# A change to a kernel

A Trainium2 kernel in raw Bass for eight cores. Each change is traced through the code before it is run; then its result is given, and at the end why.

## The inputs

The reference program's inputs, by name, type and shape, before any split over the cores:

~~~text
L0_attn_a_x: float32 [8, 2048, 1024]
L0_attn_a_Wq: float32 [1024, 1024]
L0_attn_a_Wk: float32 [1024, 1024]
L0_attn_a_Wv: float32 [1024, 1024]
L0_attn_b_norm1_w: float32 [1024]
L0_attn_b_Wq: float32 [1024, 1024]
L0_attn_b_Wk: float32 [1024, 1024]
L0_attn_b_Wv: float32 [1024, 1024]
L0_attn_b_beta_w: float32 [1024, 1]
L0_attn_b_beta_b: float32 [1]
L0_attn_b_Wo: float32 [1024, 1024]
L0_attn_b_alpha_logit: float32 [1024]
L0_attn_b_norm2_w: float32 [1024]
L0_attn_b_w_gate: float32 [1024, 2048]
L0_attn_b_w_up: float32 [1024, 2048]
L0_attn_b_w_down: float32 [2048, 1024]
L0_ffn_w_router: float32 [1024]
L0_ffn_W1: float32 [1024, 4096]
L0_ffn_b1: float32 [4096]
L0_ffn_W2: float32 [4096, 1024]
L0_ffn_b2: float32 [1024]
~~~

## The kernel

This version passes the check below. Parts that the changes do not touch are left out, as marked.

~~~python
import numpy as np
import ml_dtypes
from contextlib import ExitStack
import concourse.bass as bass
import concourse.mybir as mybir
from concourse.bass_utils import run_bass_kernel_spmd
F32 = mybir.dt.float32
BF16 = mybir.dt.bfloat16
I32 = mybir.dt.int32
AF = mybir.ActivationFunctionType
ALU = mybir.AluOpType
AX = mybir.AxisListType.X
BF = ml_dtypes.bfloat16
P = 128
B = 8
T = 2048
D = 1024
# ... lines 18 to 21 left out
NT = T // P
ND = D // P
# ... lines 24 to 26 left out
NGRP = 2 * NT
# ... lines 28 to 36 left out
    ii = np.arange(P)[None, :]
# ... lines 38 to 51 left out
SIGNALS = [
# ... lines 53 to 55 left out
    [('a_wk', 16), ('ab_wv_ld', 16), ('ab_wu0', 16)],
# ... lines 57 to 71 left out
    [('a_ownln', 16), ('ab_kev', 32)],
    [('a_owntr', 16), ('ab_dgmm', 4)],
    [('a_ownev', 16), ('ab_ssv', 1)],
    [('a_qmm', 16), ('ab_P0', 1)],
    [('a_qev', 16), ('ab_wos', 1)],
    [('a_stat', 32), ('ab_pmm', 64)],
    [('a_coef', 32), ('ab_pev', 64)],
    [('a_diag', 112), ('ab_invT', 4)],
    [('a_ymm', 64), ('ab_invTe', 4)],
    [('a_z', 16)],
    [('a_ysum', 16), ('ab_invA', 24)],
    [('a_ytr', 16), ('ab_invAe', 24)],
    [('a_yev', 16), ('ab_invC', 24)],
    [('a_mmm', 8), ('ab_invCe', 24)],
    [('a_scan', 8), ('ab_MT', 1)],
# ... lines 87 to 95 stand in the diff
    [('ab_wmm1', 16)],
    [('ab_wev0', 16)],
    [('ab_wev1', 16)],
    [('ab_umm0', 16)],
    [('ab_umm1', 16)],
    [('ab_uev0', 16)],
    [('ab_uev1', 16)],
    [('ab_omm', 16)],
    [('ab_oev', 16)],
    [('ab_xl', 16)],
    [('ab_xin0', 32)],
# ... lines 107 to 160 left out
    [('v0_ldw1', 64), ('v1_ldw1', 64)],
    [('v0_ldw2', 64), ('v1_ldw2', 64)],
# ... lines 163 to 175 left out
def build_nc():
    consts = build_consts()
    nc = bass.Bass('TRN2', target_bir_lowering=False)
    x_all = nc.dram_tensor('x_all', [B, T, D], F32, kind='ExternalInput').ap()
    wD = {}
    for nm, shape in [('aWq', [D, D]), ('aWk', [D, D]), ('aWv', [D, D]), ('f_router', [1, D]), ('fW1', [D, FF]), ('fb1', [P, FF // P]), ('fW2', [FF, D]), ('fb2', [1, D]), ('b_n1', [P, D // P]), ('bWq', [D, D]), ('bWk', [D, D]), ('bWv', [D, D]), ('b_betaw', [P, D // P]), ('b_betab', [1, 1]), ('bWo', [D, D]), ('b_alpha', [P, D // P]), ('b_n2', [P, D // P]), ('b_gate', [D, HID]), ('b_up', [D, HID]), ('b_down', [HID, D])]:
        wD[nm] = nc.dram_tensor(nm, shape, F32, kind='ExternalInput').ap()
    cD = {}
    for nm, arr in consts.items():
        dt = BF16 if arr.dtype == BF else F32
        cD[nm] = nc.dram_tensor('c_' + nm, list(arr.shape), dt, kind='ExternalInput').ap()
# ... lines 187 to 192 left out
    with es:
        b = Mem(nc, es)
        emit(b, consts, cD, wD, x_all, out, sel_dram, upd_dram, y_dram)
    return nc
def emit(b, consts, cD, wD, x_all, out, sel_dram, upd_dram, y_dram):
# ... lines 198 to 206 left out
    def sem(name):
        return handles[name]
    def at(name, count):
        return bases[name] + count
# ... lines 211 to 215 left out
    x_tok = b.sb('x_tok', (P, NT * D), F32)
# ... lines 217 to 221 left out
    ag2 = b.sb('st_ag2', (P, 2 * NT), F32)
# ... lines 223 to 242 left out
    bn12 = mv[:, 0:12 * NT]
# ... lines 244 to 246 left out
    def at_kib(name, shape, dtype, kib):
        return nc.alloc_sbuf_tensor_at(name, list(shape), dtype, offset=arena + int(kib * 1024))
    xfm16 = at_kib('xln_fm', (P, ND * T), BF16, 34)
    wg_buf = at_kib('wg_buf', (P, ND * D), BF16, 66)
    xb16 = at_kib('gate_prod', (P, 8192), BF16, 82)
    wu_buf = at_kib('wu_buf', (P, ND * D), BF16, 16)
    wd_buf = at_kib('wd_buf', (P, ND * D), BF16, 0)
    dot_scr = at_kib('dot_scr', (P, 2 * D), BF16, 116)
    m_rot = [at_kib('m_rot0', (P, D), BF16, 32), at_kib('m_rot1', (P, D), BF16, 134.25)]
    dot_scrs = [[dot_scr[:, 0:D], dot_scr[:, D:2 * D]], [m_rot[0][:, :], m_rot[1][:, :]]]
    r_bcs = [at_kib('r_bc', (P, D), F32, 120), at_kib('r_bc1', (P, D), F32, 130.25)]
    b2_bcs = [at_kib('b2_bc', (P, D), F32, 124), at_kib('b2_bc1', (P, D), F32, 84)]
    bwk = at_kib('bwk', (P, ND * D), BF16, 100)
    bwv = at_kib('bwv', (P, ND * D), BF16, 116)
    MOD_AT = [dict(xn=0, acc=0, sel_fm=34, w1=50, sel_tok=66, h1q=66, w2=84, sdg=100, cmp=108),
              dict(xn=34, acc=34, sel_fm=0, w1=98, sel_tok=66.25, h1q=66.25, w2=114, sdg=16, cmp=24)]
    MOD_SHAPE = dict(xn=((P, NT * SELW), BF16), acc=((P, 8 * D), F32), sel_fm=((P, ND * D), BF16), w1=((P, ND * D), BF16),
                     sel_tok=((P, 8 * SELW), BF16), h1q=((P, 8 * D), BF16), w2=((P, ND * D), BF16), sdg=((P, T), F32), cmp=((P, 2 * T), BF16))
    mod_buf = [{nm: at_kib(f'm{inv}_{nm}', MOD_SHAPE[nm][0], MOD_SHAPE[nm][1], kib) for nm, kib in MOD_AT[inv].items()} for inv in range(2)]
# ... lines 266 to 271 left out
    def center_router(v, r_bc):
        v.tensor_reduce(out=m_red[:, 0:1], in_=r_bc[:, :], axis=AX, op=ALU.add)
        v.drain()
        v.tensor_scalar(out=m_red[:, 0:1], in0=m_red[:, 0:1], scalar1=-1.0 / D, scalar2=None, op0=ALU.mult)
        v.drain()
        v.tensor_scalar(out=r_bc[:, :], in0=r_bc[:, :], scalar1=m_red[:, 0:1], scalar2=None, op0=ALU.add)
        v.drain()
    def router_dot_tile(v, inv, tt, i):
        v.scalar_tensor_tensor(out=dot_scrs[inv][i % 2], in0=x_tok[:, tt * D:(tt + 1) * D], scalar=1.0, in1=r_bcs[inv][:, :],
                               op0=ALU.mult, op1=ALU.mult, accum_out=m_dot[:, tt:tt + 1])
        if i % 2 == 1:
            v.drain()
    def emit_attn_a():
# ... lines 285 to 294 stand in the diff
        ownfm = at_kib('ownfm', (P, D), BF16, 118)
        y16 = at_kib('y16', (P, D), BF16, 120)
        scr_v = at_kib('scr_v', (P, 2 * D), BF16, 122)
        diag = at_kib('diag', (P, B * P), F32, 126)
        scr_s = at_kib('scr_s', (P, 3 * D), BF16, 130)
        wvs_col = yag[:, 0:ND]
        wvs_mean = yag[:, ND:ND + 1]
        es_ps = ExitStack()
        yps = [es_ps.enter_context(nc.psum_tensor(f'yps{i}', [P, D], F32)) for i in range(2)]
        qps = es_ps.enter_context(nc.psum_tensor('qps', [P, D], F32))
        trq = es_ps.enter_context(nc.psum_tensor('trq', [P, D], BF16))
# ... lines 306 to 316 left out
        def z_of(tt):
            return x_tok[:, (NT - 2 + tt % 2) * D:(NT - 1 + tt % 2) * D]
        def diag_no(n):
            return n // B * NPE + n % B + 1
        def ymm_no(u):
            return u // 4 * 4 + u % 4 + 1
# ... lines 323 to 325 left out
        def attn_a_sync(s):
            s.dma_start(out=upd_dram.ap()[0:1, :], in_=cD['zrow']).then_inc(sem('zrow'), 16)
            for h in range(4):
                s.dma_start(out=wv32[:, 2 * h * D:2 * (h + 1) * D].rearrange('p (k n) -> p k n', k=2),
                            in_=wD['aWv'].rearrange('(k p) n -> p k n', p=P)[:, 2 * h:2 * h + 2, :]).then_inc(sem(f'a_wv{h}'), 16)
            s.wait_ge(sem('a_wv2'), at('a_wv2', 16))
            for u in range(NUNIT):
                if u >= NSLOT:
                    old = u - NSLOT
                    s.wait_ge(sem('a_ymm'), at('a_ymm', ymm_no(old)))
                    if old % 4 == 3:
                        s.wait_ge(sem('a_z'), at('a_z', old // 4 + 1))
                    if old % 4 == 0:
                        s.wait_ge(sem('a_ownln'), at('a_ownln', old // 4 + 1))
                tt, bi = u // 4, 2 * (u % 4)
# ... lines 341 to 346 stand in the diff
            g.reg_mov(bc2_reg, T - 1)
            g.reg_mov(bcz_reg, T // 2)
            for nm in consts:
                g.dma_start(out=cS[nm][:, :], in_=cD[nm]).then_inc(sem('ld_c'), 16)
            g.wait_ge(sem('a_wvmm'), at('a_wvmm', 1))
            g.dma_start(out=wq16[:, :].rearrange('p (k n) -> p k n', k=ND),
                        in_=wD['aWq'].rearrange('(k p) n -> p k n', p=P)).then_inc(sem('a_wq'), 16)
            for gi in range(NGRP):
                g.wait_ge(sem('a_coef'), at('a_coef', gi + 1))
                for j in range(4):
                    n = 4 * gi + j
                    if n % B >= NPE:
                        continue
                    if gi >= 2 and j % 2 == 0:
# ... lines 361 to 374 stand in the diff
                if i >= 4:
# ... lines 376 to 387 stand in the diff
                js = [j for j in range(4) if 4 * (gi % 2) + j not in DVE_STATS]
                s.drain()
                for q, j in enumerate(js):
                    n = 4 * gi + j
                    u = unit_of(n)
                    s.wait_ge(sem(f'a_ld{u % NSLOT}'), at(f'a_ld{u % NSLOT}', 16 * (u // NSLOT + 1)))
                    s.activation(out=scr_s[:, q * D:(q + 1) * D], in_=x_tile(n), func=AF.Identity, scale=1.0 / (32.0 * D),
                                 accum_out=mv[:, 2 * n:2 * n + 1])
                s.drain()
                for q, j in enumerate(js):
                    n = 4 * gi + j
# ... lines 399 to 401 left out
            def own_norm(tt):
# ... lines 403 to 409 left out
                s.activation(out=ownln[:, :], in_=x_tile(B * tt), func=AF.Identity, scale=orst[:, tt:tt + 1],
                             bias=onmr[:, tt:tt + 1]).then_inc(sem('a_ownln'), 1)
            def z_scale(tt):
# ... lines 413 to 416 left out
                s.activation(out=z_of(tt), in_=x_tile(n), func=AF.Identity, scale=coef[:, n:n + 1]).then_inc(sem('a_z'), 1)
            def q_evict(tt):
                s.wait_ge(sem('a_qmm'), at('a_qmm', tt + 1))
                if tt >= NT - 2:
                    s.wait_ge(sem('a_ysum'), at('a_ysum', tt + 1))
                for h in range(2):
                    ii = s.activation(out=x_tok[:, tt * D + h * 512:tt * D + (h + 1) * 512],
                                      in_=qps[:, h * 512:(h + 1) * 512], func=AF.Identity)
                ii.then_inc(sem('a_qev'), 1)
# ... lines 426 to 431 left out
                                  accum_out=wvs_col[:, dt:dt + 1])
            ii.then_inc(sem('a_wvsum_s'), 1)
            for tt in range(NT):
                stats(2 * tt)
                if tt >= 1:
                    z_scale(tt - 1)
                if tt >= 2:
                    q_evict(tt - 2)
                stats(2 * tt + 1)
                own_norm(tt)
# ... lines 442 to 451 stand in the diff
                             accum_out=ag2[:, 2 * tt:2 * tt + 1])
                s.drain()
                s.activation(out=scr_s[:, D:2 * D], in_=x_tok[:, tt * D:(tt + 1) * D], func=AF.Square, scale=-1.0 / 32.0,
                             bias=ag2[:, 2 * tt:2 * tt + 1], accum_out=ag2[:, 2 * tt + 1:2 * tt + 2]).then_inc(sem('a_tstat'), 1)
        @blk.tensor
        def attn_a_tensor(t):
            t.wait_ge(sem('ld_c'), at('ld_c', total('ld_c')))
            t.wait_ge(sem('a_wvdiag'), at('a_wvdiag', 1))
            for dt in range(ND):
                ii = t.matmul(qps[:, dt * P:(dt + 1) * P], lhsT=cS['ones32'][:, :], rhs=wvd[:, dt * P:(dt + 1) * P],
                              start=True, stop=True)
            ii.then_inc(sem('a_wvmm'), 1)
            def y_rows(gi):
                tt = gi // 2
                if gi % 2 == 0 and tt >= 2:
                    t.wait_ge(sem('a_ysum'), at('a_ysum', tt - 1))
                for j in range(4):
                    n = 4 * gi + j
# ... lines 470 to 475 left out
                    if j % 2 == 1 or n % B == NPE - 1:
                        ii.then_inc(sem('a_ymm'), 1)
            def own_transpose(tt):
                t.wait_ge(sem('a_ownln'), at('a_ownln', tt + 1))
# ... lines 480 to 485 left out
            def own_project(tt):
                if tt == 0:
                    t.wait_ge(sem('a_wq'), at('a_wq', 16))
                    t.wait_ge(sem('a_coef'), at('a_coef', 1))
                else:
                    t.wait_ge(sem('a_qev'), at('a_qev', tt))
                t.wait_ge(sem('a_ownev'), at('a_ownev', tt + 1))
                for h in range(2):
                    for dt in range(ND):
                        ii = t.matmul(qps[:, h * 512:(h + 1) * 512], lhsT=ownfm[:, dt * P:(dt + 1) * P],
                                      rhs=wq16[:, dt * D + h * 512:dt * D + (h + 1) * 512],
                                      start=(dt == 0), stop=(dt == ND - 1))
                ii.then_inc(sem('a_qmm'), 1)
            def y_transpose(tt):
                t.wait_ge(sem('a_ysum'), at('a_ysum', tt + 1))
                if tt >= 1:
                    t.wait_ge(sem('a_yev'), at('a_yev', tt))
                for dt in range(ND):
                    ii = t.transpose(out=try_[:, dt * P:(dt + 1) * P], in_=y16[:, dt * P:(dt + 1) * P],
                                     identity=cS['ident16'][:, :])
                ii.then_inc(sem('a_ytr'), 1)
            y_rows(0)
            for tt in range(1, NT):
                y_rows(2 * tt - 1)
                own_transpose(tt - 1)
                y_rows(2 * tt)
                own_project(tt - 1)
# ... lines 513 to 532 stand in the diff
                if dt % 2 == 0:
                    v.wait_ge(sem(f'a_wv{dt // 2}'), at(f'a_wv{dt // 2}', 16))
                ii = v.tensor_reduce(out=wvs_col[:, dt:dt + 1], in_=wv32[:, dt * D:(dt + 1) * D], axis=AX, op=ALU.add)
            ii.then_inc(sem('a_wvsum_v'), 1)
            def tiles(gi):
                for j in range(4):
                    if j == 2 and gi % 2 == 1 and gi >= 3:
                        own_evict(gi // 2 - 1)
                        y_finish(gi // 2 - 1)
                    n = 4 * gi + j
                    u = unit_of(n)
                    v.wait_ge(sem(f'a_ld{u % NSLOT}'), at(f'a_ld{u % NSLOT}', 16 * (u // NSLOT + 1)))
                    v.scalar_tensor_tensor(out=scr_v[:, j % 2 * D:(j % 2 + 1) * D], in0=x_tile(n), scalar=1.0, in1=wvs_bc[:, :],
                                           op0=ALU.mult, op1=ALU.mult, accum_out=dotw[:, n:n + 1])
                    if 4 * (gi % 2) + j in DVE_STATS:
                        v.bn_stats(sbn[:, 0:6], x_tile(n)[:, 0:512])
                        v.bn_stats(sbn[:, 6:12], x_tile(n)[:, 512:1024])
                    elif j == 1:
                        v.drain()
                        v.bn_aggr(mv[:, 8 * gi:8 * gi + 2], sbn[:, :])
                v.drain()
            def coefs(gi):
                c0 = 4 * gi
                v.wait_ge(sem('a_stat'), at('a_stat', gi + 1))
                v.tensor_scalar(out=inv4[:, 0:4], in0=mv[:, 2 * c0 + 1:2 * c0 + 8:2], scalar1=1e-05, scalar2=None, op0=ALU.add)
                if gi % 2 == 0:
                    tt = gi // 2
                    v.tensor_scalar(out=nmean[:, tt:tt + 1], in0=mv[:, 2 * c0:2 * c0 + 1], scalar1=-1.0, scalar2=None, op0=ALU.mult)
# ... lines 561 to 563 left out
                v.tensor_tensor(out=coef[:, c0:c0 + 4], in0=dotw[:, c0:c0 + 4], in1=inv8[:, c0:c0 + 4],
                                op=ALU.mult).then_inc(sem('a_coef'), 1)
                v.drain()
            def mean_term(tt):
                c0 = B * tt
                v.tensor_tensor(out=aw8[:, 0:B], in0=coef[:, c0:c0 + B], in1=cS['mean_scale'][:, :], op=ALU.mult)
                v.drain()
                v.scalar_tensor_tensor(out=aw8[:, B:2 * B], in0=mv[:, 2 * c0:2 * c0 + 16:2], scalar=1.0, in1=aw8[:, 0:B],
                                       op0=ALU.mult, op1=ALU.mult, accum_out=nbias[:, tt:tt + 1])
            def own_evict(tt):
                v.wait_ge(sem('a_owntr'), at('a_owntr', tt + 1))
                if tt >= 1:
                    v.wait_ge(sem('a_qmm'), at('a_qmm', tt))
                v.tensor_copy(ownfm[:, :], trq[:, :]).then_inc(sem('a_ownev'), 1)
            def y_finish(tt):
                v.wait_ge(sem('a_ymm'), at('a_ymm', ymm_no(4 * tt + 3)))
                v.wait_ge(sem('a_z'), at('a_z', tt + 1))
# ... lines 581 to 583 left out
                for h in range(2):
                    ii = v.scalar_tensor_tensor(out=y16[:, h * 512:(h + 1) * 512], in0=yps[tt % 2][:, h * 512:(h + 1) * 512],
                                                scalar=nbias[:, tt:tt + 1], in1=z_of(tt)[:, h * 512:(h + 1) * 512], op0=ALU.add, op1=ALU.add)
                ii.then_inc(sem('a_ysum'), 1)
            def y_evict(tt):
                v.wait_ge(sem('a_ytr'), at('a_ytr', tt + 1))
                v.tensor_copy(y_fm3[:, :, tt * P:(tt + 1) * P],
                              try_[:, :].rearrange('p (dt t) -> p dt t', dt=ND)).then_inc(sem('a_yev'), 1)
# ... lines 592 to 594 left out
            for dt in range(ND):
                ii = v.tensor_scalar(out=wvd[:, dt * P:(dt + 1) * P], in0=cS['ident32'][:, :], scalar1=wvs_col[:, dt:dt + 1],
                                     scalar2=None, op0=ALU.mult)
            ii.then_inc(sem('a_wvdiag'), 1)
            v.wait_ge(sem('a_wvmm'), at('a_wvmm', 1))
            v.tensor_reduce(out=wvs_mean, in_=qps[:, :], axis=AX, op=ALU.add)
            v.drain()
            v.tensor_scalar(out=wvs_mean, in0=wvs_mean, scalar1=-1.0 / D, scalar2=None, op0=ALU.mult)
            v.drain()
            v.tensor_scalar(out=wvs_bc[:, :], in0=qps[:, :], scalar1=wvs_mean, scalar2=None, op0=ALU.add)
# ... lines 605 to 619 left out
            def router_dot(i):
                c, side = divmod(i, 2)
                tt = c + side * (NT // 2)
                v.wait_ge(sem(f'a_xadd{i % 4}'), at(f'a_xadd{i % 4}', 16 * (i // 4 + 1)))
                router_dot_tile(v, 0, tt, i)
            v.wait_ge(sem('v0_ldr'), at('v0_ldr', 16))
            center_router(v, r_bcs[0])
            for c in range(ND):
                sc = s_fm[:, (c % 2) * T:(c % 2 + 1) * T]
                v.wait_ge(sem('a_mmm'), at('a_mmm', c + 1))
                v.tensor_tensor_scan(out=sc[:, 1:T], data0=decay[:, 1:T], data1=mps[c % 2][:, 1:T], initial=0.0,
                                     op0=ALU.mult, op1=ALU.add).then_inc(sem('a_scan'), 1)
                v.drain()
                v.tensor_copy(sc[:, 0:1], sc[:, 1:2])
                v.drain()
                for side in range(2):
# ... lines 636 to 646 stand in the diff
        v.bn_stats(bn12[:, 12 * tt + 6:12 * tt + 12], x_tok[:, tt * D + 512:(tt + 1) * D])
    bstat = inv8
    ab_beta = bstat[:, 0:NT]
    ab_eb = bstat[:, 16:24]
    ab_asig = bstat[:, 24:32]
    ab_rstd = bstat[:, 32:48]
    ab_ms = bstat[:, 48:64]
    ab_ss = bstat[:, 64:96]
    ab_bb = bstat[:, 96:97]
    ab_q2 = bstat[:, 97:113]
    ab_kn = yag[:, 112:128]
# ... lines 658 to 668 left out
    def norm_stats(v, j):
        v.wait_ge(sem(f'ab_xin{j}'), at(f'ab_xin{j}', 32))
        for tt in (2 * j, 2 * j + 1):
            v.bn_stats(bn12[:, 12 * tt:12 * tt + 6], x_tok[:, tt * D:tt * D + 512])
            v.bn_stats(bn12[:, 12 * tt + 6:12 * tt + 12], x_tok[:, tt * D + 512:(tt + 1) * D])
    def norm_group_roots(v, g):
        v.drain()
        for tt in range(4 * g, 4 * g + 4):
            v.bn_aggr(ag2[:, 2 * tt:2 * tt + 2], bn12[:, 12 * tt:12 * tt + 12])
        v.drain()
        var4 = ag2[:, 8 * g + 1:8 * g + 8:2]
        v.tensor_scalar(out=ab_v8[:, 8 * g:8 * g + 4], in0=var4, scalar1=1e-05, scalar2=None, op0=ALU.add)
        v.tensor_scalar(out=ab_v8[:, 8 * g + 4:8 * g + 8], in0=var4, scalar1=1.0 + 1e-06, scalar2=1e-11, op0=ALU.mult, op1=ALU.add)
# ... lines 682 to 686 left out
    def norm_scales(v, g):
        v.wait_ge(sem('ab_sq'), at('ab_sq', g + 1))
        mean4 = ag2[:, 8 * g:8 * g + 8:2]
        v.tensor_copy(ab_s1[:, 4 * g:4 * g + 4], ab_sq8[:, 8 * g:8 * g + 4])
        v.scalar_tensor_tensor(out=ab_nb[:, 4 * g:4 * g + 4], in0=mean4, scalar=-1.0, in1=ab_sq8[:, 8 * g:8 * g + 4],
                               op0=ALU.mult, op1=ALU.mult)
        v.tensor_copy(asc[:, 4 * g:4 * g + 4], ab_sq8[:, 8 * g + 4:8 * g + 8])
        v.scalar_tensor_tensor(out=bsc[:, 4 * g:4 * g + 4], in0=mean4, scalar=-1.0, in1=ab_sq8[:, 8 * g + 4:8 * g + 8],
                               op0=ALU.mult, op1=ALU.mult).then_inc(sem('ab_asc'), 1)
    def emit_mod(inv):
        V = f'v{inv}_'
        NQ4 = FF // D
        L = mod_buf[inv]
        xn, acc, sel_fm, sel_tok, h1q, w1, w2 = (L[k] for k in ('xn', 'acc', 'sel_fm', 'sel_tok', 'h1q', 'w1', 'w2'))
# ... lines 701 to 721 left out
        def mod_gpsimd(g):
# ... lines 723 to 728 left out
            for q in range(1, NQ4):
                g.wait_ge(sem(V + 'h1mm'), at(V + 'h1mm', 16 * q))
                g.dma_start(out=w1[:, :].rearrange('p (k n) -> p k n', k=ND),
                            in_=wD['fW1'].rearrange('(k p) n -> p k n', p=P)[:, :, q * D:(q + 1) * D]).then_inc(sem(V + 'ldw1'), 16)
                g.wait_ge(sem(V + 'h2mm'), at(V + 'h2mm', 16 * q))
                g.dma_start(out=w2[:, :].rearrange('p (k n) -> p k n', k=ND),
                            in_=wD['fW2'].rearrange('(k p) n -> p k n', p=P)[:, q * ND:(q + 1) * ND, :]).then_inc(sem(V + 'ldw2'), 16)
                if inv == 0 and q == 1:
                    g.dma_start(out=bwk[:, :].rearrange('p (k n) -> p k n', k=ND), in_=wD['bWk'].rearrange('(k p) n -> p k n', p=P)).then_inc(sem('ab_wk_ld'), 16)
                    g.dma_start(out=n1w, in_=wD['b_n1']).then_inc(sem('ab_vecs'), 16)
                    g.dma_start(out=n2w, in_=wD['b_n2']).then_inc(sem('ab_vecs'), 16)
                    g.dma_start(out=alph, in_=wD['b_alpha']).then_inc(sem('ab_vecs'), 16)
                    g.dma_start(out=btw, in_=wD['b_betaw']).then_inc(sem('ab_vecs'), 16)
                    g.dma_start(out=swv_tmp[0:1, 0:1], in_=wD['b_betab']).then_inc(sem('ab_vecs'), 16)
                if inv == 0 and q == 2:
                    g.wait_ge(sem(V + 'h2ev'), at(V + 'h2ev', 16))
                    g.dma_start(out=bwv[:, :].rearrange('p (k n) -> p k n', k=ND), in_=wD['bWv'].rearrange('(k p) n -> p k n', p=P)).then_inc(sem('ab_wv_ld'), 16)
            if inv == 0:
                g.wait_ge(sem('zrow'), at('zrow', 16))
                g.wait_ge(sem(V + 'gidx'), at(V + 'gidx', 4))
                for tt in range(NT):
# ... lines 750 to 754 left out
                    g.indirect_dma_start(out=x_tok[:, tt * D:(tt + 1) * D], out_offset=None, in_=upd_dram.ap()[0:1 + P * min(tt + 1, 8), :],
                                         in_offset=bass.IndirectOffsetOnAxis(idx_add[:, tt:tt + 1], axis=0), bounds_check=bcz_reg,
                                         oob_is_err=True, compute_op=ALU.add).then_inc(sem(f'ab_xin{tt // 2}'), 16)
            else:
                g.wait_ge(sem(V + 'xst'), at(V + 'xst', 64))
                for rt in range(8):
                    g.wait_ge(sem(V + 'fin'), at(V + 'fin', rt + 1))
                    g.indirect_dma_start(out=out, out_offset=bass.IndirectOffsetOnAxis(idx_sel[:, rt:rt + 1], axis=0),
                                         in_=acc[:, rt * D:(rt + 1) * D], in_offset=None, bounds_check=bc2_reg, oob_is_err=True,
                                         compute_op=ALU.add).then_inc(sem(V + 'sadd'), 16)
                g.wait_ge(sem(V + 'sadd'), at(V + 'sadd', 128))
        @blk.sync
        def mod_sync(s):
# ... lines 768 to 773 left out
                for rt in range(8):
                    s.wait_ge(sem(V + 'fin'), at(V + 'fin', rt + 1))
                    if rt >= 2:
                        s.wait_ge(sem(V + f'upd{rt % 2}'), at(V + f'upd{rt % 2}', 16 * (rt // 2)))
                    s.dma_start(out=upd_dram.ap()[1 + rt * P:1 + (rt + 1) * P, :], in_=acc[:, rt * D:(rt + 1) * D]).then_inc(sem(V + f'upd{rt % 2}'), 16)
            else:
                dv = out.rearrange('(tt p) d -> p tt d', p=P)
                xv = x_tok[:, :].rearrange('p (tt d) -> p tt d', tt=NT)
                for j in range(4):
                    s.wait_ge(sem(V + 'xln'), at(V + 'xln', 4 * (j + 1)))
                    s.dma_start(out=dv[:, 4 * j:4 * j + 4, :], in_=xv[:, 4 * j:4 * j + 4, :]).then_inc(sem(V + 'xst'), 16)
# ... lines 785 to 791 stand in the diff
            v.reciprocal(out=m_rec[:, :], in_=m_rec[:, :]).then_inc(sem(V + 'inv'), 1)
            v.wait_ge(sem(V + 'rstd'), at(V + 'rstd', 1))
            v.drain()
            v.tensor_tensor(out=m_score[:, :], in0=m_dot[:, :], in1=st['rstd'][:, :], op=ALU.mult).then_inc(sem(V + 'score'), 1)
            v.scalar_tensor_tensor(out=st['nmr'][:, :], in0=ag2[:, 0::2], scalar=mean_f, in1=st['rstd'][:, :], op0=ALU.mult, op1=ALU.mult)
            v.tensor_scalar(out=st['rstd1'][:, :], in0=st['rstd'][:, :], scalar1=1.0, scalar2=None, op0=ALU.add).then_inc(sem(V + 'nmr'), 1)
            v.drain()
            for g in range(4):
                v.tensor_tensor(out=sdg[:, g * 512:(g + 1) * 512].rearrange('p (q t) -> p q t', q=4),
                                in0=cS['ident32'][:, :].unsqueeze(1).to_broadcast([P, 4, P]),
                                in1=m_score[:, 4 * g:4 * g + 4].unsqueeze(2).to_broadcast([P, 4, P]), op=ALU.mult).then_inc(sem(V + 'sdiag'), 1)
            v.tensor_copy(meta_i, cS['tokid'][:, :])
            def rank_step(J):
# ... lines 805 to 809 left out
                ii = v.scalar_tensor_tensor(out=cmp_[:, c0:c0 + P], in0=bc[:, J * P:(J + 1) * P], scalar=m_score[:, J:J + 1],
                                            in1=cS['mask_jlt'][:, :], op0=ALU.is_le, op1=ALU.mult, accum_out=m_a2[:, J:J + 1])
                if n > 0:
                    ii = v.tensor_scalar(out=cmp_[:, c0 + P:c0 + P + n], in0=bc[:, (J + 1) * P:T], scalar1=m_score[:, J:J + 1],
                                         scalar2=None, op0=ALU.is_le, op1=ALU.add, accum_out=m_a1[:, J:J + 1])
                ii.then_inc(sem(V + 'cmp'), 1)
            def rank_finish(g):
# ... lines 817 to 819 left out
                v.tensor_tensor(out=m_nb[:, cols], in0=m_a1[:, cols], in1=m_a2[:, cols], op=ALU.add)
                for J in range(lo, hi):
                    v.tensor_reduce(out=m_red[:, J:J + 1], in_=rk[:, J:J + 16 * J + 1:16], axis=AX, op=ALU.add)
# ... lines 823 to 825 left out
                v.scalar_tensor_tensor(out=m_flag[:, cols], in0=m_red[:, cols], scalar=-(T // 2), in1=m_nb[:, cols], op0=ALU.add, op1=ALU.is_lt)
                v.drain()
                n = min(hi + 1, NT) - lo - 1
                v.tensor_tensor_scan(out=m_cum[:, lo + 1:lo + 1 + n], data0=cS['ones32'][:, 0:n], data1=m_flag[:, lo:lo + n],
                                     initial=m_cum[:, lo:lo + 1], op0=ALU.mult, op1=ALU.add).then_inc(sem(V + 'flag'), 1)
                v.scalar_tensor_tensor(out=m_nb[:, cols], in0=m_flag[:, cols], scalar=0.0, in1=cS['tokbig'][:, cols], op0=ALU.is_equal, op1=ALU.mult)
            def place(g):
# ... lines 833 to 835 left out
                v.tensor_tensor(out=idx_tok[:, cols], in0=pos[:, cols], in1=m_nb[:, cols], op=ALU.add).then_inc(sem(V + 'idx'), 1)
                if inv == 0:
                    v.scalar_tensor_tensor(out=idx_add[:, cols], in0=pos[:, cols], scalar=1.0, in1=m_flag[:, cols],
                                           op0=ALU.add, op1=ALU.mult).then_inc(sem(V + 'gidx'), 1)
# ... lines 840 to 858 left out
            for m in range(64):
# ... lines 860 to 865 left out
                v.tensor_tensor(out=a_, in0=h2ps[m % 4][:, :], in1=b2_bc[:, h * 512:(h + 1) * 512] if q == 0 else a_,
                                op=ALU.add).then_inc(sem(V + 'h2ev'), 1)
# ... lines 868 to 870 left out
        def mod_scalar(s):
# ... lines 872 to 876 left out
            for tt in range(NT):
                s.activation(out=xn[:, tt * SELW:tt * SELW + D], in_=x_tok[:, tt * D:(tt + 1) * D], func=AF.Identity,
                             scale=st['rstd'][:, tt:tt + 1], bias=st['nmr'][:, tt:tt + 1]).then_inc(sem(V + 'xn'), 1)
            for tt in range(NT):
                s.activation(out=x_tok[:, tt * D:(tt + 1) * D], in_=x_tok[:, tt * D:(tt + 1) * D], func=AF.Identity,
# ... lines 882 to 895 left out
        def mod_tensor(t):
            if inv == 0:
                t.wait_ge(sem('a_scan'), at('a_scan', ND))
# ... lines 899 to 927 left out
            for q in range(NQ4):
                t.wait_ge(sem(V + 'ldw1'), at(V + 'ldw1', 16 * (q + 1)))
                for u in range(16):
# ... lines 931 to 936 left out
                    for dt in range(ND):
                        ii = t.matmul(h1ps[n % 4][:, :], lhsT=w1[:, dt * D + ft * P:dt * D + (ft + 1) * P],
# ... lines 939 to 941 left out
                for u in range(16):
# ... lines 943 to 948 left out
                    for ff in range(8):
                        ii = t.matmul(h2ps[m % 4][:, :], lhsT=h1q[:, ff * D + rt * P:ff * D + (rt + 1) * P],
                                      rhs=w2[:, ff * D + h * 512:ff * D + (h + 1) * 512], start=ff == 0, stop=ff == 7)
# ... lines 952 to 958 left out
    def m_group_sums(v, lo, hi):
        v.drain()
        for tt in range(lo, hi):
            v.bn_aggr(ag2[:, 2 * tt:2 * tt + 2], bn12[:, 12 * tt:12 * tt + 12])
        v.drain()
        v.tensor_tensor(out=ab_ms[:, lo:hi], in0=ag2[:, 2 * lo:2 * hi:2], in1=ag2[:, 2 * lo:2 * hi:2], op=ALU.mult)
        v.drain()
        v.scalar_tensor_tensor(out=ab_ms[:, lo:hi], in0=ag2[:, 2 * lo + 1:2 * hi:2], scalar=1e-06, in1=ab_ms[:, lo:hi],
                               op0=ALU.add, op1=ALU.add)
# ... lines 968 to 973 left out
    def m_normalize(s, tt):
        if tt >= 2:
            s.wait_ge(sem('ab_m_htr'), at('ab_m_htr', tt - 1))
        s.activation(out=m_rot[tt % 2][:, :], in_=x_tok[:, tt * D:(tt + 1) * D], func=AF.Identity,
# ... lines 978 to 986 left out
    def m_evict(v, tt):
        v.wait_ge(sem('ab_m_htr'), at('ab_m_htr', tt + 1))
        v.tensor_tensor(out=xfm16[:, :].rearrange('p (dt t) -> p dt t', dt=ND)[:, :, tt * P:(tt + 1) * P],
                        in0=mtr[tt % 2][:, :].rearrange('p (dt t) -> p dt t', dt=ND),
                        in1=n2w.unsqueeze(2).to_broadcast([P, ND, P]), op=ALU.mult).then_inc(sem('ab_m_hev'), 1)
    def emit_attnb():
        V = 'ab_'
        NSB = 4
        v_fm = at_kib('v_fm', (P, ND * T), BF16, 0)
        q_fm = at_kib('q_fm', (P, ND * T), BF16, 0)
        u_tok = at_kib('u_tok', (P, NT * D), BF16, 98)
        h_fm = at_kib('h_fm', (P, ND * T), BF16, 66)
        gq3 = at_kib('gq3', (P, 16384), BF16, 66)
        k_fm = at_kib('k_fm', (P, ND * T), BF16, 34)
        inv_mt = at_kib('inv_mt', (P, NT * P), BF16, 130)
        xt16 = x_tok.bitcast(BF16)
# ... lines 1003 to 1064 left out
        def attn_b_gpsimd(g):
            g.wait_ge(sem(V + 'hem'), at(V + 'hem', 4))
            g.wait_ge(sem(V + 'xst0'), at(V + 'xst0', 16))
            g.dma_start(out=bwo.rearrange('p (k n) -> p k n', k=ND), in_=wD['bWo'].rearrange('(k p) n -> p k n', p=P)).then_inc(sem(V + 'wo_ld'), 16)
            g.wait_ge(sem(V + 'hem'), at(V + 'hem', 8))
            g.wait_ge(sem(V + 'xst1'), at(V + 'xst1', 16))
            g.dma_start(out=bwq.rearrange('p (k n) -> p k n', k=ND), in_=wD['bWq'].rearrange('(k p) n -> p k n', p=P)).then_inc(sem(V + 'wq_ld'), 16)
        @blk.sync
        def attn_b_sync(s):
            xv_ = x_tok[:, :].rearrange('p (tt d) -> p tt d', tt=NT)
# ... lines 1075 to 1081 left out
            for i in range(NT):
# ... lines 1083 to 1089 left out
                s.dma_start(out=x_tok[:, i * D:(i + 1) * D], in_=y_dram[i * P:(i + 1) * P, :]).then_inc(sem(V + f'xrl{i % 4}'), 16)
        @blk.vector
        def attn_b_vector(v):
            def h_evict(tt):
                v.wait_ge(sem(V + 'htr'), at(V + 'htr', tt + 1))
                sb, tl = divmod(tt, 4)
                v.tensor_tensor(out=h_fm[:, sb * 4096:(sb + 1) * 4096].rearrange('p (dt t) -> p dt t', dt=ND)[:, :, tl * P:(tl + 1) * P],
                                in0=htr[tt % 2][:, :].rearrange('p (dt t) -> p dt t', dt=ND),
                                in1=n1w.unsqueeze(2).to_broadcast([P, ND, P]), op=ALU.mult).then_inc(sem(V + 'hev'), 1)
# ... lines 1099 to 1120 left out
            v.tensor_scalar(out=ab_eb[:, :], in0=ab_asig[:, :], scalar1=-1.0, scalar2=1.0, op0=ALU.mult, op1=ALU.add)
# ... lines 1122 to 1124 left out
            for c in range(ND):
                v.wait_ge(sem(V + 'vmm'), at(V + 'vmm', c + 1))
                v.tensor_tensor_scan(out=v_fm[:, c * T:(c + 1) * T], data0=ab_eb[:, c:c + 1].to_broadcast([P, T]), data1=big[c % 2][:, :],
                                     initial=0.0, op0=ALU.mult, op1=ALU.add).then_inc(sem(V + 'vscan'), 1)
            v.wait_ge(sem(V + 'wo_ld'), at(V + 'wo_ld', 16))
            for dt in range(ND):
                ii = v.tensor_scalar(out=bwo[:, dt * D:(dt + 1) * D], in0=bwo[:, dt * D:(dt + 1) * D], scalar1=ab_asig[:, dt:dt + 1],
                                     scalar2=None, op0=ALU.mult)
# ... lines 1133 to 1135 left out
            for g in range(4):
                v.wait_ge(sem(V + 'dgmm'), at(V + 'dgmm', g + 1))
                for q in range(4):
                    k = 4 * g + q
                    v.scalar_tensor_tensor(out=inv_p[:, k * P:(k + 1) * P], in0=dgram[g][:, q * P:(q + 1) * P], scalar=1.0,
                                           in1=cS['ident32'][:, :], op0=ALU.mult, op1=ALU.mult, accum_out=ab_ss[:, k:k + 1])
# ... lines 1142 to 1147 left out
            v.scalar_tensor_tensor(out=ab_negc, in0=ab_q2[:, :], scalar=-1.0, in1=ab_beta[:, :], op0=ALU.mult, op1=ALU.mult)
            v.drain()
            for k in range(NT):
                ii = v.scalar_tensor_tensor(out=inv_p[:, k * P:(k + 1) * P], in0=dgram[k // 4][:, k % 4 * P:(k % 4 + 1) * P],
                                            scalar=ab_negc[:, k:k + 1], in1=cS['mask_gt'][:, :], op0=ALU.mult, op1=ALU.mult)
            ii.then_inc(sem(V + 'P0'), 1)
            v.drain()
            for g, kind, lev in INV:
                cols = slice(g * 512, (g + 1) * 512)
                k = 6 * g + lev
                if kind == 'T':
                    v.wait_ge(sem(V + 'invT'), at(V + 'invT', g + 1))
                    v.tensor_copy(inv_pt, bank0h[:, :])
                    v.tensor_tensor(out=inv_mt[:, cols].rearrange('p (q t) -> p q t', q=4), in0=bank0h[:, :].rearrange('p (q t) -> p q t', q=4),
                                    in1=cS['ident16'][:, :].unsqueeze(1).to_broadcast([P, 4, P]), op=ALU.add).then_inc(sem(V + 'invTe'), 1)
# ... lines 1163 to 1168 left out
                else:
                    v.wait_ge(sem(V + 'invC'), at(V + 'invC', k))
                    v.drain()
                    v.tensor_tensor(out=inv_mt[:, cols], in0=bankC[:, :], in1=inv_mt[:, cols], op=ALU.add).then_inc(sem(V + 'invCe'), 1)
                    if lev == 6:
                        v.drain()
                        for q in range(4):
                            kk = 4 * g + q
                            ii = v.tensor_scalar(out=inv_mt[:, kk * P:(kk + 1) * P], in0=inv_mt[:, kk * P:(kk + 1) * P],
                                                 scalar1=ab_negc[:, kk:kk + 1], scalar2=None, op0=ALU.mult)
                        if g == 3:
                            ii.then_inc(sem(V + 'MT'), 1)
            def qk_evict(I, j):
# ... lines 1182 to 1185 left out
                if j >= 4 * I:
                    ii = v.tensor_tensor(out=dst[:, jj * P:(jj + 1) * P], in0=bankQ[:, jj * P:(jj + 1) * P],
                                         in1=cS['mask_jle'][:, :], op=ALU.mult)
# ... lines 1189 to 1193 left out
            def o_add(i):
                v.wait_ge(sem(V + 'xl'), at(V + 'xl', i + 1))
                v.wait_ge(sem(V + 'omm'), at(V + 'omm', i + 1))
                for h in range(2):
                    lo = i * D + h * 512
                    ii = v.tensor_tensor(out=x_tok[:, lo:lo + 512], in0=o_ps[h][:, :], in1=x_tok[:, lo:lo + 512], op=ALU.add)
                ii.then_inc(sem(V + 'oev'), 1)
                bn_tile_hook(v, i)
# ... lines 1202 to 1226 left out
        def attn_b_scalar(s):
            def h_tile(tt):
# ... lines 1229 to 1232 left out
                s.activation(out=m_rot[tt % 2][:, :], in_=x_tok[:, tt * D:(tt + 1) * D], func=AF.Identity,
# ... lines 1234 to 1279 left out
            for i in range(NT):
# ... lines 1281 to 1293 left out
                s.activation(out=x_tok[:, i * D:(i + 1) * D], in_=x_tok[:, i * D:(i + 1) * D], func=AF.Identity, scale=ab_s1[:, i:i + 1],
# ... lines 1295 to 1490 left out
    def emit_mlp():
# ... lines 1492 to 1495 left out
        def mlp_vector(v):
            for tt in range(14, NT):
                m_evict(v, tt)
            def block_stats(tb):
                for tt in range(4 * tb, 4 * tb + 4):
                    v.wait_ge(sem(V + f'pk{tt % 4}'), at(V + f'pk{tt % 4}', 16 * (tt // 4 + 1)))
                    v.bn_stats(bn12[:, 12 * tt:12 * tt + 6], x_tok[:, tt * D:tt * D + 512])
                    v.bn_stats(bn12[:, 12 * tt + 6:12 * tt + 12], x_tok[:, tt * D + 512:(tt + 1) * D])
                    router_dot_tile(v, 1, tt, tt)
                v.drain()
                for tt in range(4 * tb, 4 * tb + 4):
                    v.bn_aggr(ag2[:, 2 * tt:2 * tt + 2], bn12[:, 12 * tt:12 * tt + 12])
            for fh in range(2):
                for tb in range(NTB):
                    gidx = fh * NTB + tb
                    for ft in range(ND):
# ... lines 1512 to 1515 left out
                        ii = v.tensor_tensor(out=prod_t[:, ft * 512:(ft + 1) * 512], in0=psA[2 + ft % 2][:, 0:512], in1=gate_t[:, ft * 512:(ft + 1) * 512], op=ALU.mult)
                        ii.then_inc(sem(V + 'm_pev'), 1)
                    for ttl in range(4):
# ... lines 1519 to 1521 left out
                        for nh in range(2):
                            src = psA[4 + ttl % 2][:, 0:512] if nh == 0 else psR[:, ttl % 2 * 512:ttl % 2 * 512 + 512]
                            v.tensor_tensor(out=x_tok[:, tt * D + nh * 512:tt * D + (nh + 1) * 512], in0=src, in1=x_tok[:, tt * D + nh * 512:tt * D + (nh + 1) * 512], op=ALU.add).then_inc(sem(V + 'm_xadd'), 1)
# ... lines 1525 to 1588 left out
        def mlp_gpsimd(g):
            def load_gate(fh):
                g.dma_start(out=wg_buf[:, :].rearrange('p (k n) -> p k n', k=ND), in_=wD['b_gate'].rearrange('(k p) n -> p k n', p=P)[:, :, fh * D:(fh + 1) * D]).then_inc(sem(V + f'wg{fh}'), 16)
            def load_up(fh):
                g.dma_start(out=wu_buf[:, :].rearrange('p (k n) -> p k n', k=ND), in_=wD['b_up'].rearrange('(k p) n -> p k n', p=P)[:, :, fh * D:(fh + 1) * D]).then_inc(sem(V + f'wu{fh}'), 16)
            def load_down(fh):
                g.dma_start(out=wd_buf[:, :].rearrange('p (k n) -> p k n', k=ND), in_=wD['b_down'].rearrange('(k p) n -> p k n', p=P)[:, fh * ND:(fh + 1) * ND, :]).then_inc(sem(V + f'wd{fh}'), 16)
# ... lines 1596 to 1604 left out
            g.dma_start(out=r_bcs[1][:, :], in_=wD['f_router'][0, :].partition_broadcast(P)).then_inc(sem('v1_ldr'), 16)
            g.dma_start(out=mod_buf[1]['w1'][:, :].rearrange('p (k n) -> p k n', k=ND),
                        in_=wD['fW1'].rearrange('(k p) n -> p k n', p=P)[:, :, 0:D]).then_inc(sem('v1_ldw1'), 16)
            g.dma_start(out=mod_buf[1]['w2'][:, :].rearrange('p (k n) -> p k n', k=ND),
                        in_=wD['fW2'].rearrange('(k p) n -> p k n', p=P)[:, 0:ND, :]).then_inc(sem('v1_ldw2'), 16)
# ... lines 1610 to 1615 left out
            for tt in range(NT):
# ... lines 1617 to 1619 left out
                g.dma_start(out=x_tok[:, tt * D:(tt + 1) * D], in_=y_dram[tt * P:(tt + 1) * P, :],
                            accum_op=ALU.add).then_inc(sem(V + f'pk{tt % 4}'), 16)
            g.dma_start(out=b2_bcs[1][:, :], in_=wD['fb2'][0, :].partition_broadcast(P)).then_inc(sem('v1_ldb2'), 16)
# ... lines 1623 to 1626 left out
def kernel(L0_attn_a_x, L0_attn_a_Wq, L0_attn_a_Wk, L0_attn_a_Wv, L0_attn_b_norm1_w, L0_attn_b_Wq, L0_attn_b_Wk, L0_attn_b_Wv, L0_attn_b_beta_w, L0_attn_b_beta_b, L0_attn_b_Wo, L0_attn_b_alpha_logit, L0_attn_b_norm2_w, L0_attn_b_w_gate, L0_attn_b_w_up, L0_attn_b_w_down, L0_ffn_w_router, L0_ffn_W1, L0_ffn_b1, L0_ffn_W2, L0_ffn_b2):
# ... lines 1628 to 1637 left out
    for c in range(B):
        m = dict(common)
        m['x_all'] = np.ascontiguousarray(np.concatenate([x[c:c + 1], x[:c], x[c + 1:]]))
# ... lines 1641 to 1643 left out
~~~

## The check

Each version is built for the chip and then run in the instruction-level simulator with its race detector on. The run must end, and the outputs must be finite and agree with the reference within bounds. A version can fail by a data race, a semaphore race, a deadlock, NaN or inf, wrong values, a read of memory that it has not written, or a refusal by the build. The simulator fills memory that was never written with NaN and refuses most reads of bytes that still belong to an earlier tile.

## Change 1, to the kernel above

~~~diff
--- before.py
+++ after.py
@@ -87,9 +87,11 @@
     [('a_prod', 16), ('ab_tmm0', 36)],
     [('a_xadd0', 64), ('ab_wk_ld', 16), ('ab_wd0', 16)],
     [('a_xadd1', 64), ('ab_wo_ld', 16), ('ab_wg1', 16)],
-    [('a_xadd2', 64), ('ab_wq_ld', 16), ('ab_wu1', 16)],
-    [('a_xadd3', 64)],
-    [('a_tstat', 16), ('ab_tev0', 36)],
+    [('a_xadd2', 48), ('ab_wq_ld', 16), ('ab_wu1', 16)],
+    [('a_xadd3', 48)],
+    [('a_xlast', 32)],
+    [('a_xsum', 2)],
+    [('a_tstat', 15), ('ab_tev0', 36)],
     [('ab_tmm1', 40)],
     [('ab_tev1', 40)],
     [('ab_wmm0', 16)],
@@ -285,10 +287,11 @@
         wv32 = at_kib('wv32', (P, ND * D), F32, 0)
         y_fm = at_kib('y_fm', (P, ND * T), BF16, 0)
         wq16 = at_kib('wq16', (P, ND * D), BF16, 32)
-        wk16 = at_kib('wk16', (P, ND * D), BF16, 32)
+        wk16 = at_kib('wk16', (P, ND * D), BF16, 64)
+        x_last = at_kib('x_last', (P, 2 * D), F32, 48)
         ring = at_kib('ring', (P, 2 * NSLOT * D), F32, 48)
         wvd = at_kib('wvd', (P, D), F32, 32)
-        s_fm = at_kib('s_fm', (P, 2 * T), F32, 66)
+        s_fm = at_kib('s_fm', (P, 2 * T), F32, 32)
         decay = at_kib('decay', (P, T), F32, 100)
         wvs_bc = at_kib('wvs_bc', (P, D), F32, 112)
         ownln = at_kib('ownln', (P, D), BF16, 116)
@@ -341,6 +344,11 @@
                 k = u % NSLOT
                 s.dma_start(out=ring[:, 2 * k * D:2 * (k + 1) * D].rearrange('p (q d) -> p q d', q=2),
                             in_=x_all[bi:bi + 2, tt * P:(tt + 1) * P, :].rearrange('b p d -> p b d')).then_inc(sem(f'a_ld{k}'), 16)
+            s.wait_ge(sem('a_ymm'), at('a_ymm', ymm_no(4 * (NT - 2) + 1)))
+            s.wait_ge(sem('a_ownln'), at('a_ownln', NT - 1))
+            for side in range(2):
+                tt = ND - 1 + side * (NT // 2)
+                s.dma_start(out=x_last[:, side * D:(side + 1) * D], in_=x_all[0, tt * P:(tt + 1) * P, :]).then_inc(sem('a_xlast'), 16)
         @blk.gpsimd
         def attn_a_gpsimd(g):
             g.reg_mov(bc_reg, T // 2 - 1)
@@ -361,14 +369,16 @@
                         g.wait_ge(sem('a_ymm'), at('a_ymm', ymm_no(unit_of(n - B))))
                     g.tensor_scalar(out=diag_of(n), in0=cS['ident32'][:, :], scalar1=coef[:, n:n + 1], scalar2=1.0,
                                     op0=ALU.mult, op1=ALU.mult).then_inc(sem('a_diag'), 1)
-            g.wait_ge(sem('a_qmm'), at('a_qmm', NT))
-            g.dma_start(out=wk16[:, :].rearrange('p (k n) -> p k n', k=ND),
-                        in_=wD['aWk'].rearrange('(k p) n -> p k n', p=P)).then_inc(sem('a_wk'), 16)
+                if gi == NGRP - 2:
+                    g.wait_ge(sem('a_ymm'), at('a_ymm', ymm_no(4 * (NT - 2) + 3)))
+                    g.wait_ge(sem('a_z'), at('a_z', NT - 1))
+                    g.dma_start(out=wk16[:, :].rearrange('p (k n) -> p k n', k=ND),
+                                in_=wD['aWk'].rearrange('(k p) n -> p k n', p=P)).then_inc(sem('a_wk'), 16)
             g.wait_ge(sem('a_ytr'), at('a_ytr', NT))
             g.dma_start(out=r_bcs[0][:, :], in_=wD['f_router'][0, :].partition_broadcast(P)).then_inc(sem('v0_ldr'), 16)
             g.dma_start(out=b2_bcs[0][:, :], in_=wD['fb2'][0, :].partition_broadcast(P)).then_inc(sem('v0_ldb2'), 16)
             g.dma_start(out=fb1_s[:, :], in_=wD['fb1']).then_inc(sem('ld_fb1'), 16)
-            for i in range(NT):
+            for i in range(NT - 2):
                 c, side = divmod(i, 2)
                 tt = c + side * (NT // 2)
                 g.wait_ge(sem('a_prod'), at('a_prod', i + 1))
@@ -376,12 +386,11 @@
                     g.wait_ge(sem(f'a_xadd{i % 4}'), at(f'a_xadd{i % 4}', 16 * (i // 4)))
                 g.dma_start(out=x_tok[:, tt * D:(tt + 1) * D], in_=x_all[0, tt * P:(tt + 1) * P, :],
                             accum_op=ALU.add).then_inc(sem(f'a_xadd{i % 4}'), 16)
-                if i == 7:
-                    g.dma_start(out=mod_buf[0]['w1'][:, :].rearrange('p (k n) -> p k n', k=ND),
-                                in_=wD['fW1'].rearrange('(k p) n -> p k n', p=P)[:, :, 0:D]).then_inc(sem('v0_ldw1'), 16)
-                if i == 11:
-                    g.dma_start(out=mod_buf[0]['w2'][:, :].rearrange('p (k n) -> p k n', k=ND),
-                                in_=wD['fW2'].rearrange('(k p) n -> p k n', p=P)[:, 0:ND, :]).then_inc(sem('v0_ldw2'), 16)
+            g.wait_ge(sem('a_xsum'), at('a_xsum', 2))
+            g.dma_start(out=mod_buf[0]['w1'][:, :].rearrange('p (k n) -> p k n', k=ND),
+                        in_=wD['fW1'].rearrange('(k p) n -> p k n', p=P)[:, :, 0:D]).then_inc(sem('v0_ldw1'), 16)
+            g.dma_start(out=mod_buf[0]['w2'][:, :].rearrange('p (k n) -> p k n', k=ND),
+                        in_=wD['fW2'].rearrange('(k p) n -> p k n', p=P)[:, 0:ND, :]).then_inc(sem('v0_ldw2'), 16)
         @blk.scalar
         def attn_a_scalar(s):
             def stats(gi):
@@ -442,10 +451,13 @@
             z_scale(NT - 1)
             q_evict(NT - 2)
             q_evict(NT - 1)
-            for i in range(NT):
+            for i in range(NT - 1):
                 c, side = divmod(i, 2)
                 tt = c + side * (NT // 2)
-                s.wait_ge(sem(f'a_xadd{i % 4}'), at(f'a_xadd{i % 4}', 16 * (i // 4 + 1)))
+                if i == NT - 2:
+                    s.wait_ge(sem('a_xsum'), at('a_xsum', 1))
+                else:
+                    s.wait_ge(sem(f'a_xadd{i % 4}'), at(f'a_xadd{i % 4}', 16 * (i // 4 + 1)))
                 if i == 0:
                     s.drain()
                 s.activation(out=scr_s[:, 0:D], in_=x_tok[:, tt * D:(tt + 1) * D], func=AF.Identity, scale=1.0 / (32.0 * D),
@@ -513,20 +525,25 @@
                 y_transpose(tt - 1)
             y_rows(2 * NT - 1)
             own_transpose(NT - 1)
-            own_project(NT - 1)
-            y_transpose(NT - 1)
-            t.wait_ge(sem('a_yev'), at('a_yev', NT))
-            t.wait_ge(sem('a_qev'), at('a_qev', NT))
-            t.wait_ge(sem('a_wk'), at('a_wk', 16))
-            for c in range(ND):
-                if c >= 2:
-                    t.wait_ge(sem('a_scan'), at('a_scan', c - 1))
-                for nq in range(4):
+            def k_products(c, nqs):
+                for nq in nqs:
                     for dt in range(ND):
                         ii = t.matmul(mps[c % 2][:, nq * 512:(nq + 1) * 512], lhsT=wk16[:, dt * D + c * P:dt * D + (c + 1) * P],
                                       rhs=y_fm[:, dt * T + nq * 512:dt * T + (nq + 1) * 512],
                                       start=(dt == 0), stop=(dt == ND - 1))
-                ii.then_inc(sem('a_mmm'), 1)
+                return ii
+            own_project(NT - 1)
+            y_transpose(NT - 1)
+            t.wait_ge(sem('a_wk'), at('a_wk', 16))
+            t.wait_ge(sem('a_yev'), at('a_yev', NT - 1))
+            k_products(0, (0, 1, 2))
+            t.wait_ge(sem('a_yev'), at('a_yev', NT))
+            k_products(0, (3,)).then_inc(sem('a_mmm'), 1)
+            t.wait_ge(sem('a_qev'), at('a_qev', NT))
+            for c in range(1, ND):
+                if c >= 2:
+                    t.wait_ge(sem('a_scan'), at('a_scan', c - 1))
+                k_products(c, range(4)).then_inc(sem('a_mmm'), 1)
         @blk.vector
         def attn_a_vector(v):
             for dt in (0, 1, 4, 5):
@@ -636,11 +653,24 @@
                     tt = c + side * (NT // 2)
                     v.tensor_tensor(out=x_tok[:, tt * D:(tt + 1) * D], in0=x_tok[:, tt * D:(tt + 1) * D],
                                     in1=sc[:, side::2], op=ALU.mult).then_inc(sem('a_prod'), 1)
-                if c >= 1:
+                if 1 <= c < ND - 1:
                     router_dot(2 * c - 2)
                     router_dot(2 * c - 1)
-            router_dot(NT - 2)
-            router_dot(NT - 1)
+            v.wait_ge(sem('a_xlast'), at('a_xlast', 32))
+            v.drain()
+            for side in range(2):
+                tt = ND - 1 + side * (NT // 2)
+                v.tensor_tensor(out=x_tok[:, tt * D:(tt + 1) * D], in0=x_tok[:, tt * D:(tt + 1) * D],
+                                in1=x_last[:, side * D:(side + 1) * D], op=ALU.add).then_inc(sem('a_xsum'), 1)
+            v.drain()
+            router_dot(NT - 4)
+            router_dot(NT - 3)
+            bn_tile_hook(v, NT - 1)
+            router_dot_tile(v, 0, ND - 1, NT - 2)
+            router_dot_tile(v, 0, NT - 1, NT - 1)
+            v.bn_aggr(ag2[:, 2 * NT - 2:2 * NT], bn12[:, 12 * (NT - 1):12 * NT])
+            v.drain()
+            v.tensor_scalar(out=ag2[:, 2 * NT - 2:2 * NT - 1], in0=ag2[:, 2 * NT - 2:2 * NT - 1], scalar1=1.0 / 32.0, scalar2=None, op0=ALU.mult)
     def bn_tile_hook(v, tt):
         v.drain()
         v.bn_stats(bn12[:, 12 * tt:12 * tt + 6], x_tok[:, tt * D:tt * D + 512])
@@ -785,7 +815,7 @@
         @blk.vector
         def mod_vector(v):
             if inv == 0:
-                v.wait_ge(sem('a_tstat'), at('a_tstat', NT))
+                v.wait_ge(sem('a_tstat'), at('a_tstat', NT - 1))
             v.drain()
             v.tensor_scalar(out=m_rec[:, :], in0=ag2[:, 1::2], scalar1=1e-05, scalar2=None, op0=ALU.add)
             v.drain()
~~~

### Trace

1. Hunks in order.
- SIGNALS: `a_xadd2` and `a_xadd3` become 48, `a_xlast` 32 and `a_xsum` 2 are new, `a_tstat` becomes 15.
- Buffers: `wk16` moves from 32 to 64 KiB, `s_fm` from 66 to 32, and `x_last` is new at 48.
- Sync: two loads into `x_last`.
- GpSimd: the `wk16` load moves into the group loop at gi=30, the `a_qmm` wait goes, the add loop stops at 14, and w1 and w2 load after `a_xsum`.
- Scalar: 15 statistics trips, the last waiting on `a_xsum`.
- Tensor: `k_products`, with c=0 split around `a_yev` and `a_qev` waited later.
- Vector: dots 12 and 13 move, tiles 7 and 15 are added on chip, and tile 15's statistics are made there.
- `mod_vector`: waits for `a_tstat` NT-1.

2. Counts. With i=0..13, i%4 = 0 holds {0,4,8,12} and 1 holds {1,5,9,13}: 64 each. Residues 2 and 3 have three trips each: 48. `a_xlast` gets 2×16, `a_xsum` two, `a_tstat` i=0..14, so 15. `v0_ldw1` still gets one load here and three in `mod_gpsimd`. All totals match the table, so `at()` for later sharers such as `ab_wq_ld` and `ab_tev0` stays right. Both `a_xlast` loads share a semaphore, but its only wait is for 32, the full sum.

3. Ring geometry. NSLOT is not printed. The ring starts at 48 KiB with 8 KiB slots and `wvs_bc` is live at 112, so at most 8 slots fit. With 8, even token tiles use slots 0-3 (48-80) and odd ones 4-7 (80-112). Unit 56 lies in 48-56, units 58 and 59 in 64-80.

4. Does `x_last` (2·1024·4 = 8 KiB, 48-56) overwrite live data? It covers unit 56, tiles 112 and 113. Sync waits `ymm_no(57)` = 58 and `a_ownln` 15. The matmuls of those tiles need diagonals made after `a_coef` 29, which follows the Vector reads and the wait for `a_stat` 29; `own_norm(14)` is the remaining reader and gives `a_ownln` 15. The matmul signal is on the matmul itself. No unit 64 reloads slot 0.

5. `wk16` at 64-80. The last readers of units 58 and 59 are the PE matmuls (a_ymm 60), `z_scale(14)` on tile 119 (a_z 15), and the dots and statistics, which precede `a_coef` 30. The load waits for both 60 and 15. This closes. It is a casting load from GpSimd, as that queue permits.

6. Can that wait inside the GpSimd loop deadlock, since diagonals of group 31 come after it? a_ymm 60 needs groups up to 29 only. a_z 15 comes in Scalar's trip tt=15 after `stats(30)` and before `stats(31)`. Its coefficients are from group 29. Vector's `tiles(29)` waits on `y_finish(13)`: a_ymm 56 and a_z 14. PE reaches `y_rows(29)` after `own_project(13)`, needing a_qev 13 and a_ownev 14, both earlier. No edge leads to group 31. The body lines of `z_scale` at 413 to 416 are left out.

7. `s_fm` at 32-48 covers `wq16` and `wvd`. The first scan waits a_mmm 1, and PE runs `own_project(15)`, the last `wq16` reader, before `k_products(0)`; matmuls complete in order. In the mod stage `xn` starts at 0 and may pass 32, and `sel_fm` takes 34-50. Is a later write ordered after Vector's reads of `s_fm`? The `xn` activation takes `st['nmr']` as bias, which Vector writes after all products and drains. The wait itself is in lines left out. `sel_fm` depends on the ranking, later still.

8. The removed `a_qmm` NT wait in front of `r_bcs[0]` (120-124) and `b2_bcs[0]` (124-128). Those bytes hold `y16`, `scr_v` and part of `diag`. `a_ytr` 16 follows `y_rows(31)`, `own_project(15)` and the read of `y16` on PE, and `y_finish(15)` follows the last `scr_v` write.

9. Early K products. mps[0] is 8 KiB, four banks. The printed allocation gives yps0 banks 0-1, yps1 2-3, qps 4-5, trq one more; `try_` and `mps` are in omitted lines, apparently bank 7 and reuse from bank 0. nq 0..2 write banks 0-2. `y_transpose(15)` already waited a_ysum 16, so both `yps` are read out. `q_evict(15)` may still read banks 4-5 and `y_evict(15)` `try_`; c=1 starts after a_yev 16 and a_qev 16. Source columns 0..1535 are token tiles 0..11, inside a_yev 15; nq=3 waits for 16. While tile 15 is evicted at columns 1920-2047, nothing reads there.

10. a_mmm 1 formerly implied a_qev 16. Does Vector now read an unevicted Q tile? c=0 multiplies tiles 0 and 8. `own_project(15)` waited a_qev 15 before `k_products(0)`, so tiles 0..14 are ready. Tile 15 is read at c=7, after a_mmm 8, which has a_qev 16. Closed.

11. Last two residual adds. a_prod still reaches 16 but DMA trips stop at i=13 (tiles 6 and 14), so tiles 7 and 15 have no other adder. `v.wait_ge(a_xlast, 32)` and `v.drain()` precede the adds, another drain follows. Operands are fp32 SBUF, same partitions. `x_all[0]` is the same source the DMA used. Scalar's i=14 is tile 7, released by `a_xsum` 1, the side-0 add.

12. Dots: c=1..6 give 0..11, then 12, 13, and `router_dot_tile` for 7 and 15; sixteen in all. The drain in the i=15 call separates `bn_stats` from `bn_aggr`.

13. Tile 15 statistics. The Scalar form leaves mean/32 in the even column and variance in the odd: Square with scale -1/32 summed over 1024. `bn_aggr` gives mean and variance; the mean is then multiplied by 1/32 after a drain. Units match, and `mod_vector` drains before reading. `bn12` columns 180-191 are old `mv` values, whose uses ended with `y_finish(15)` and a_ownln 16. Scalar writes other `ag2` columns.

14. w1 (50-66) covers `x_last` and the start of `wk16`; w2 (84-100) old ring. `a_xsum` 2 follows both reads of `x_last` and Vector's wait for a_mmm 8, after the last `wk16` read, and `y_finish(15)` for the ring. No other writer is touched.

15. Weighing. No fault follows from the printed lines. The riskiest new access is the early `k_products(0, (0, 1, 2))` into banks still near the Q and Y evictions; `y_transpose(15)`'s wait on `a_ysum` and the later `a_qev` wait close it, given the inferred bank order. The forecast is a pass, with residual risk in the omitted allocation and wait lines.

Verdict before the run: it passes the check (chance of passing: 86 in 100).

### Result

The version passed the check. It also gave the right result on a Trainium2 chip.

## Why change 1 passed

A near version failed with a data race:

~~~text
RaceCondition: Single-core race (core 0)
WRITE(m0_w1_61) without proper synchronization with prior op READ(x_last_80) which is DVE instruction #497, but this WRITE is only synchronized with DVE instructions through #495. The current op is SDMA packets on SWDGE queue 0 (qPoolDynamic) engines 0,1,2,3,4,5,6,7,8,9,10,11,12,13,14,15 (#33 on engine 0).
Prior Instruction I-3391 : DVE TensorTensor out=[dt.float32@x_tok_set+15360:[[16384, 128], [1, 1024]]] in=[dt.float32@x_tok_set+15360:[[16384, 128], [1, 1024]], dt.float32@x_last_80_set+1024:[[2048, 128], [1, 1024]]] op=AluOpType.add  update:S[a_xsum]++1
[cut]
~~~

From that version to this one:

~~~diff
--- before.py
+++ after.py
@@ -387,5 +387,5 @@
                 g.dma_start(out=x_tok[:, tt * D:(tt + 1) * D], in_=x_all[0, tt * P:(tt + 1) * P, :],
                             accum_op=ALU.add).then_inc(sem(f'a_xadd{i % 4}'), 16)
-            g.wait_ge(sem('a_prod'), at('a_prod', NT))
+            g.wait_ge(sem('a_xsum'), at('a_xsum', 2))
             g.dma_start(out=mod_buf[0]['w1'][:, :].rearrange('p (k n) -> p k n', k=ND),
                         in_=wD['fW1'].rearrange('(k p) n -> p k n', p=P)[:, :, 0:D]).then_inc(sem('v0_ldw1'), 16)
~~~

The place that the near version broke is the reuse of the new buffer `x_last` by `w1`. `x_last` lies at 48-56 KiB and `mod_buf[0]['w1']` at 50-66, so both loaded halves are hit: 50-52 of the first, 52-56 of the second. Vector reads them after the last two products, in the adds that raise `a_xsum`. The line that keeps the load back is `g.wait_ge(sem('a_xsum'), at('a_xsum', 2))`, met only when both adds have completed.

The near version waited for `a_prod` at NT. That count comes from the products, which stand before the adds on Vector. The message fits: the SWDGE write of `m0_w1_61` was synchronized with DVE only through #495, while DVE #497 read `x_last_80_set+1024`, the side-1 add into `x_tok_set+15360` (tile 15). The DVE queue keeps program order, but a semaphore raised by an earlier instruction says nothing of a later one. The deciding rule comes from the message and the code: the overwriting DMA must wait on an increment carried by the last reader, or by something ordered after that reader's completion.

The same wait covers the last `wk16` reads (64-66), since Vector passed `a_mmm` 8 before the last products.

The trace in hindsight. The forecast was right, and step 14 decided it: it placed `w1` on `x_last` and closed the overlap with `a_xsum` 2. One slip there: "w1 (50-66) covers `x_last`"; it covers 50-56 of 48-56, and the ordering argument stands. Step 15 ranked the early `k_products` as riskiest, while the near version broke at the step 14 wait.

Step 3 took NSLOT as 8 without seeing it; step 9 inferred the banks of `try_` and `mps`; steps 6 and 7 leaned on left-out bodies of `z_scale` and the `xn` wait. The passing run shows no race or deadlock at these places, but does not print the values assumed.

To carry over. When a change adds a late reader of a buffer that a DMA will overwrite, check that the DMA waits on a semaphore raised by that reader itself or by something ordered after its completion, not by an earlier instruction of the same engine.
